# A change to a kernel

A Trainium2 kernel in Tile for eight cores. Each change is traced through the code before it is run; then its result is given, and at the end why.

## The inputs

From the reference program:

~~~python
kernel_name = 'mk_seq_preln_d1_jaxref_r8_11cc29'
~~~

The reference program's inputs, by name, type and shape, before any split over the cores:

~~~text
L0_attn_x: bfloat16 [4, 256, 512]
L0_attn_in_proj_w: bfloat16 [18560, 512]
L0_attn_conv_w: bfloat16 [10240, 1, 4]
L0_attn_conv_b: bfloat16 [10240]
L0_attn_dt_bias: bfloat16 [128]
L0_attn_A_log: bfloat16 [128]
L0_attn_D: bfloat16 [128]
L0_attn_norm_w: bfloat16 [8192]
L0_attn_out_proj_w: bfloat16 [512, 8192]
L0_ffn_w1: bfloat16 [1792, 512]
L0_ffn_w1_scale: bfloat16 [14, 4]
L0_ffn_w3: bfloat16 [1792, 512]
L0_ffn_w3_scale: bfloat16 [14, 4]
L0_ffn_w2: bfloat16 [512, 1792]
L0_ffn_w2_scale: bfloat16 [4, 14]
~~~

## The kernel

This version passes the check below.

~~~python
import numpy as np
import ml_dtypes
import concourse.bass as bass
import concourse.tile as tile
from concourse import mybir
BF = mybir.dt.bfloat16
F32 = mybir.dt.float32
ACT = mybir.ActivationFunctionType
ALU = mybir.AluOpType
ENG = mybir.EngineType
GROUPS = [list(range(8))]
def input_shard_spec():
    ab = ("core_a", "core_b")
    abh = ("core_a", "core_b", "hbm")
    return {
        "L0_attn_dt_bias": (abh,),
        "L0_attn_A_log": (abh,),
        "L0_attn_D": (abh,),
        "L0_attn_norm_w": (abh,),
        "L0_attn_out_proj_w": (None, abh),
        "L0_ffn_w1": ("hbm", ab),
        "L0_ffn_w1_scale": ("hbm", ab),
        "L0_ffn_w3": ("hbm", ab),
        "L0_ffn_w3_scale": ("hbm", ab),
        "L0_ffn_w2": (ab, "hbm"),
        "L0_ffn_w2_scale": (ab, "hbm"),
    }
def kernel(tc, ins, outs):
    from contextlib import ExitStack
    nc = tc.nc
    V, S, PE, G, SY = nc.vector, nc.scalar, nc.tensor, nc.gpsimd, nc.sync
    x = ins["L0_attn_x"].rearrange("b (z p) d -> p (b z) d", p=128)
    w_in = ins["L0_attn_in_proj_w"]
    out = outs[0]
    es = ExitStack()
    with es:
        cst = es.enter_context(tc.tile_pool(name="cst", bufs=1))
        wk = es.enter_context(tc.tile_pool(name="wk", bufs=2))
        dr = es.enter_context(tc.tile_pool(name="dr", bufs=1, space=bass.MemoryType.DRAM))
        ps = es.enter_context(tc.tile_pool(name="ps", bufs=1, space=bass.MemoryType.PSUM))
        es.enter_context(tc.manual_schedule(engines={ENG.Activation, ENG.PE, ENG.DVE, ENG.Pool, ENG.SP}))
        cnt = {}
        def mm(shape, dt, name):
            return ps.tile(shape, dt, name=name, tag="mm", bufs=5)
        pid = nc.partition_id()
        idn = np.zeros((128, 192), dtype=np.float32)
        idn[:, 0:128] = np.eye(128)
        idn[0:64, 128:192] = np.eye(64)
        idn[64:128, 128:192] = np.eye(64)
        ident_d = nc.inline_tensor(idn.astype(ml_dtypes.bfloat16), name="ident_c")
        cm = np.zeros((128, 800), dtype=np.float32)
        cm[:, 0:128] = np.triu(np.ones((128, 128)))
        cm[0, 128:192] = 1
        cm[1, 192:256] = 1
        for r in range(8):
            for p in range(16):
                for t in range(5):
                    cm[16 * r + p, 256 + 80 * t + 16 * t + p] = 1
                for t in range(3):
                    cm[16 * r + p, 656 + 48 * t + 16 * t + p] = 1
        cm_d = nc.inline_tensor(cm.astype(ml_dtypes.bfloat16), name="cm_c")
        idf_d = nc.inline_tensor(np.eye(16, dtype=np.float32), name="idf_c")
        xa = cst.tile([128, 8, 512], BF, name="xa")
        SY.dma_start(out=xa[:, 0:2, :], in_=x[:, 0:2, :])
        idt = cst.tile([128, 192], BF, name="idt")
        G.dma_start(out=idt[:], in_=ident_d[:, :])
        ident, ident2 = idt[:, 0:128], idt[:, 128:192]
        wn = cst.tile([128, 18, 512], BF, name="wn")
        S.dma_start(out=wn[:, 0:2, :], in_=w_in[16384:18432].rearrange("(n g p) d -> g p n d", n=2, g=8)[bass.ds(pid, 1)].rearrange("g p n d -> (g p) n d"))
        wn_dt = cst.tile([16, 512], BF, name="wn_dt")
        S.dma_start(out=wn_dt[:], in_=w_in[bass.ds(pid * 16 + 18432, 16), :])
        SY.dma_start(out=xa[:, 2:4, :], in_=x[:, 2:4, :])
        cwr = cst.tile([64, 128, 4], BF, name="cwr")
        cwd = ins["L0_attn_conv_w"].rearrange("(n p) o k -> n p (o k)", p=128)
        cwh = ins["L0_attn_conv_w"].rearrange("(j a p) o k -> j a p (o k)", a=2, p=128)
        for a in range(2):
            S.dma_start(out=cwr[32 * a : 32 * a + 1], in_=cwd[bass.ds(pid + (64 + 8 * a), 1), :, :])
            S.dma_start(out=cwr[32 * a + 1 : 32 * a + 5], in_=cwh[bass.ds(pid * 4, 4), a])
        rows = cst.tile([20, 128], BF, name="rows")
        V.memset(rows[:], 0.0)
        cb = ins["L0_attn_conv_b"]
        G.dma_start(out=rows[8:10, :], in_=cb[8192:10240].rearrange("(a g q) -> g a q", a=2, g=8)[bass.ds(pid, 1)].rearrange("g a q -> (g a) q"))
        G.dma_start(out=rows[10:18, :], in_=cb.rearrange("(n p) -> n p", p=128)[bass.ds(pid * 8, 8), :])
        for i, nm in enumerate(("dt_bias", "A_log")):
            G.dma_start(out=rows[18 + i : 19 + i, 0:16], in_=ins[f"L0_attn_{nm}"].rearrange("(o h) -> o h", o=1))
        G.dma_start(out=rows[0:8, :], in_=ins["L0_attn_norm_w"].rearrange("(n p) -> n p", p=128))
        def ld_w(t0, n, base):
            SY.dma_start(out=wn[:, t0 : t0 + n, :], in_=w_in[bass.ds(pid * 1024 + base, 128 * n), :].rearrange("(n p) d -> p n d", p=128))
        ld_w(2, 2, 8192)
        ld_w(4, 2, 8192 + 256)
        ld_w(6, 2, 8192 + 512)
        ld_w(8, 2, 8192 + 768)
        ld_w(10, 4, 0)
        ld_w(14, 4, 512)
        cmt = cst.tile([128, 800], BF, name="cmt")
        SY.dma_start(out=cmt[:], in_=cm_d[:, :])
        SY.dma_start(out=xa[:, 4:8, :], in_=x[:, 4:8, :])
        d28 = cst.tile([2, 8], BF, name="d28")
        SY.dma_start(out=d28[:], in_=ins["L0_attn_D"].rearrange("(c h) -> h c", h=2))
        idf = cst.tile([16, 16], F32, name="idf")
        SY.dma_start(out=idf[:], in_=idf_d[:, :])
        nhalf = cst.tile([128, 1], F32, name="nhalf")
        G.memset(nhalf[:], -0.5)
        zer = cst.tile([128, 256], BF, name="zer")
        V.memset(zer[:], 1.0)
        ones = cst.tile([128, 1], BF, name="ones")
        G.memset(ones[:], 1.0)
        hps = [cst.tile([128, 2, 260], BF, name=f"hp{i}") for i in range(5)]
        for t in hps:
            G.memset(t[:, :, 0:4], 0.0)
        wdtT = cst.tile([128, 4, 16], BF, name="wdtT")
        def rsqrt_eps(dst, src, mul):
            n, p = dst.shape[1], dst.shape[0]
            tmp = wk.tile([128, 8], F32, name="rs_tmp", bufs=3)
            V.tensor_scalar(out=tmp[0:p, 0:n], in0=src, scalar1=mul, scalar2=1e-5, op0=ALU.mult, op1=ALU.add)
            G.tensor_tensor(out=dst, in0=tmp[0:p, 0:n], in1=nhalf[0:p, 0:1].to_broadcast([p, n]), op=ALU.pow)
        xnT, lnst = {}, {}
        def stat_z(b, z):
            if z == 0:
                lnst[b] = (wk.tile([128, 2, 2], F32, name="mv"), wk.tile([128, 2], F32, name="ln_rs"))
            mv, rs = lnst[b]
            st = wk.tile([128, 6], F32, name="bn_st")
            V.bn_stats(out=st[:], in_=xa[:, 2 * b + z, :])
            V.bn_aggr(out=mv[:, z, :], in_=st[:])
            if z == 1:
                rsqrt_eps(rs[:], mv[:, :, 1], 1.0)
        def ln_stat(b):
            stat_z(b, 0)
            stat_z(b, 1)
        xns = {}
        def ln_n(b):
            mv, rs = lnst[b]
            xns[b] = []
            for z in range(2):
                xn = wk.tile([128, 512], BF, name="xn")
                V.tensor_scalar(out=xn[:], in0=xa[:, 2 * b + z, :], scalar1=mv[:, z, 0:1], scalar2=rs[:, z : z + 1], op0=ALU.subtract, op1=ALU.mult)
                xns[b].append(xn)
        def ln_t(b):
            xT = wk.tile([128, 4, 256], BF, name="xT", bufs=3)
            pt = mm([128, 4, 256], BF, "ptx")
            for z in range(2):
                for k in range(4):
                    PE.transpose(pt[:, k, 128 * z : 128 * z + 128], xns[b][z][:, 128 * k : 128 * k + 128], ident)
            if b % 2:
                S.copy(out=xT[:], in_=pt[:])
            else:
                V.tensor_copy(out=xT[:], in_=pt[:])
            xnT[b] = xT
        WT = cst.tile([128, 4, 2304], BF, name="WT")
        def wtrans(e2, eng):
            pt = mm([128, 4, 256], BF, "ptw")
            for k in range(4):
                for e in range(2):
                    if e2 < 5:
                        o_ = pt[:, k, :].rearrange("p (e a q) -> p a e q", e=2, a=2)[:, e]
                    else:
                        o_ = pt[:, k, 128 * e : 128 * e + 128]
                    PE.transpose(o_, wn[:, 2 * e2 + e, 128 * k : 128 * k + 128], ident)
            if eng is S:
                S.copy(out=WT[:, :, 256 * e2 : 256 * e2 + 256], in_=pt[:])
            else:
                V.tensor_copy(out=WT[:, :, 256 * e2 : 256 * e2 + 256], in_=pt[:])
        warm = mm([128, 256], F32, "warm")
        for i in range(30):
            PE.matmul(warm[:], lhsT=zer[:, 0:128], rhs=zer[:], start=True, stop=True)
        stat_z(0, 0)
        stat_z(0, 1)
        stat_z(1, 0)
        ln_n(0)
        stat_z(1, 1)
        wtrans(0, S)
        ln_t(0)
        ptd = mm([128, 4, 16], BF, "ptd")
        for k in range(4):
            PE.transpose(ptd[:, k, :], wn_dt[:, 128 * k : 128 * k + 128], idt[0:16, 0:16])
        V.tensor_copy(out=wdtT[:], in_=ptd[:])
        wtrans(1, V)
        ptr = mm([128, 68], BF, "ptr")
        for k in range(4):
            for a in range(2):
                for e in range(2):
                    c0 = 20 + 12 * k + 6 * e
                    PE.transpose(ptr[64 * a : 64 * a + 64, c0 : c0 + 5], cwr[32 * a : 32 * a + 5, 64 * e : 64 * e + 64, k], idt[32 * a : 32 * a + 5, 32 * a : 32 * a + 5])
        PE.transpose(ptr[:, 0:20], rows[:], idt[0:20, 0:20])
        par = cst.tile([128, 68], F32, name="par")
        V.tensor_copy(out=par[:, 0:20], in_=ptr[:, 0:20])
        V.tensor_copy(out=par[:, 20:68].rearrange("p (n j) -> p n j", j=6)[:, :, 0:5], in_=ptr[:, 20:68].rearrange("p (n j) -> p n j", j=6)[:, :, 0:5])
        dgw = cst.tile([128, 10, 4, 64], BF, name="dgw")
        def mk_dgw(c):
            V.tensor_tensor(out=dgw[:, c], in0=ident2.unsqueeze(1).to_broadcast([128, 4, 64]),
                            in1=par[:, 20 + 6 * (c % 2) + c // 2 : 68 : 12].unsqueeze(2).to_broadcast([128, 4, 64]), op=ALU.mult)
        Acol = cst.tile([16, 1], F32, name="Acol")
        S.activation(Acol[:], par[0:16, 19:20], ACT.Exp)
        V.tensor_scalar(out=Acol[:], in0=Acol[:], scalar1=-1.0, scalar2=None, op0=ALU.mult)
        tri = cmt[:, 0:128]
        dtts, asums, Acs, ads, ALs = {}, {}, {}, {}, {}
        def dt_mm(b):
            pd = mm([16, 256], F32, "pd")
            for k in range(4):
                PE.matmul(pd[:], lhsT=wdtT[:, k, :], rhs=xnT[b][:, k, :], start=(k == 0), stop=(k == 3))
            dt_ = wk.tile([16, 256], F32, name="dt_", bufs=2)
            S.activation(dt_[:], pd[:], ACT.Softplus, bias=par[0:16, 18:19])
            Acs[b] = dt_
        def dt_a(b):
            dt_ = Acs[b]
            V.tensor_scalar(out=dt_[:], in0=dt_[:], scalar1=0.0, scalar2=100.0, op0=ALU.max, op1=ALU.min)
            dtb = wk.tile([16, 256], BF, name="dtb", bufs=2)
            V.tensor_copy(out=dtb[:], in_=dt_[:])
            V.tensor_scalar(out=dt_[:], in0=dt_[:], scalar1=Acol[:, 0:1], scalar2=None, op0=ALU.mult)
            Ac = wk.tile([16, 256], F32, name="Ac", bufs=2)
            V.tensor_tensor_scan(out=Ac[:], data0=zer[0:16, :], data1=dt_[:], initial=0.0, op0=ALU.mult, op1=ALU.add)
            ad = dr.tile([16, 256], F32, name=f"ad{b}")
            SY.dma_start(out=ad[:], in_=Ac[:])
            ads[b] = ad
            Acs[b] = (dtb, Ac)
        def dt_b(b):
            dtb, Ac = Acs[b]
            pdt = mm([128, 2, 16], BF, "pdt")
            pas = mm([128, 2, 16], F32, "pas")
            for tb in range(2):
                PE.transpose(pdt[:, tb, :], dtb[:, 128 * tb : 128 * tb + 128], idt[0:16, 0:16])
            for tb in range(2):
                PE.transpose(pas[:, tb, :], Ac[:, 128 * tb : 128 * tb + 128], idf[:])
            dtt = wk.tile([128, 2, 16], BF, name="dtt")
            V.tensor_copy(out=dtt[:], in_=pdt[:])
            dtts[b] = dtt
            asum = wk.tile([128, 2, 16], F32, name="asum")
            V.tensor_copy(out=asum[:], in_=pas[:])
            asums[b] = asum
        def al_dma(b):
            ALs[b] = []
            for q in range(2):
                al = cst.tile([128, 8, 256], F32, name=f"AL{q}_{b}", tag=f"AL{q}")
                SY.dma_start(out=al[:], in_=ads[b][8 * q : 8 * q + 8, :].partition_broadcast(128))
                ALs[b].append(al)
        hsTs, sgs, xchs = {}, {}, {}
        hpb = {}
        def proj(b, c0):
            pp = mm([128, 2, 256], F32, "pp")
            for i in range(2):
                c = c0 + i
                for k in range(4):
                    PE.matmul(pp[:, i, :], lhsT=WT[:, k, 128 * c : 128 * c + 128], rhs=xnT[b][:, k, :], start=(k == 0 and i == 0), stop=(k == 3), skip_group_check=True)
            return pp
        def a_proj(b, j):
            pp = proj(b, 2 * j)
            hp = hps[cnt.setdefault("hp", 0) % 5]
            cnt["hp"] += 1
            hpb[j] = hp
            if b == 0 and j % 2 == 0:
                V.tensor_copy(out=hp[:, :, 4:260], in_=pp[:])
            else:
                S.copy(out=hp[:, :, 4:260], in_=pp[:])
        def a_conv(b, js):
            hsT = hsTs[b]
            pcs = [ps.tile([128, 2, 256], F32, name=f"pc{a}", tag=f"pc{a}", bufs=1) for a in range(2)]
            for i, j in enumerate(js):
                for k in range(4):
                    for e in range(2):
                        for a in range(2):
                            PE.matmul(pcs[a][64 * e : 64 * e + 64, i, :], lhsT=dgw[64 * a : 64 * a + 64, 2 * j + e, k, :],
                                      rhs=hpb[j][64 * a : 64 * a + 64, e, 1 + k : 257 + k], start=(k == 0 and i == 0), stop=(k == 3), skip_group_check=True)
            for i, j in enumerate(js):
                for a in range(2):
                    c = 2 * j + a
                    S.activation(hsT[:, c, :], pcs[a][:, i, :], ACT.Silu, bias=par[:, 8 + c : 9 + c])
        gps = {}
        def g_proj(b, j):
            gps[j] = proj(b, 10 + 2 * j)
        def g_silu(b, j):
            pp = gps.pop(j)
            S.activation(sgs[b][:, 2 * j : 2 * j + 2, :], pp[:], ACT.Silu)
        def xch_half(b, z):
            if z == 0:
                xchs[b] = wk.tile([128, 2, 16, 64], BF, name="xch", bufs=2)
            xch = xchs[b]
            pt = mm([128, 16, 64], BF, "ptx2")
            ptf = pt[:].rearrange("p h d -> p (h d)")
            for c in range(8):
                PE.transpose(ptf[:, 128 * c : 128 * c + 128], hsTs[b][:, 2 + c, 128 * z : 128 * z + 128], ident)
            V.tensor_tensor(out=xch[:, z], in0=pt[:], in1=dtts[b][:, z, :].unsqueeze(2).to_broadcast([128, 16, 64]), op=ALU.mult)
        def a_thunks(b):
            hsTs[b] = wk.tile([128, 10, 256], BF, name="hsT")
            sgs[b] = wk.tile([128, 8, 256], BF, name="sg")
            d = {f"P{j}": (lambda j=j: a_proj(b, j)) for j in range(5)}
            d.update(C01=lambda: a_conv(b, (0, 1)), C23=lambda: a_conv(b, (2, 3)), C4=lambda: a_conv(b, (4,)))
            d.update({f"GP{j}": (lambda j=j: g_proj(b, j)) for j in range(4)})
            d.update({f"GS{j}": (lambda j=j: g_silu(b, j)) for j in range(4)})
            d.update({f"G{j}": (lambda j=j: (g_proj(b, j), g_silu(b, j))) for j in range(4)})
            d.update({f"X{z}": (lambda z=z: xch_half(b, z)) for z in range(2)})
            return d
        def go(d, names):
            for n_ in names.split():
                d[n_]()
        M0s, M1s = {}, {}
        def e_thunks(b):
            hsT = hsTs[b]
            d = {}
            cb0 = wk.tile([128, 256], BF, name="cb0")
            cb1 = wk.tile([128, 128], BF, name="cb1")
            if b == 3:
                big = cst.tile([128, 8, 256], BF, name="big", tag="WT")
                M0 = [F2X[:, 7168:9216].rearrange("p (h l) -> p h l", h=8), big]
                M1 = [wk.tile([128, 8, 128], BF, name="M1l", tag="xT", bufs=3) for q in range(2)]
            else:
                M0 = [wk.tile([128, 8, 256], BF, name="M0", bufs=2) for _ in range(2)]
                M1 = [wk.tile([128, 8, 128], BF, name="M1", bufs=2) for _ in range(2)]
            M0s[b], M1s[b] = M0, M1
            asum = asums[b]
            Ds = {}
            def cb():
                pcb = mm([128, 384], F32, "pcb")
                PE.matmul(pcb[:, 0:256], lhsT=hsT[:, 0, 0:128], rhs=hsT[:, 1, :], start=True, stop=True, skip_group_check=True)
                PE.matmul(pcb[:, 256:384], lhsT=hsT[:, 0, 128:256], rhs=hsT[:, 1, 128:256], start=False, stop=True, skip_group_check=True)
                V.tensor_tensor(out=cb0[:, 0:128], in0=pcb[:, 0:128], in1=tri, op=ALU.mult)
                V.tensor_copy(out=cb0[:, 128:256], in_=pcb[:, 128:256])
                V.tensor_tensor(out=cb1[:], in0=pcb[:, 256:384], in1=tri, op=ALU.mult)
            def sub(u):
                if u > 5:
                    return
                q, i = divmod(u, 3)
                l0, sb = (0 if i == 0 else 128), (1 if i == 2 else 0)
                Ds[u] = wk.tile([128, 8, 128], F32, name="Dt", bufs=4)
                D = Ds[u]
                G.tensor_tensor(out=D[:], in0=ALs[b][q][:, :, l0 : l0 + 128],
                                in1=asum[:, sb, 8 * q : 8 * q + 8].unsqueeze(2).to_broadcast([128, 8, 128]), op=ALU.subtract)
            def mul(o_, c_, w):
                V.tensor_tensor(out=o_, in0=o_, in1=c_.unsqueeze(1).to_broadcast([128, 8, w]), op=ALU.mult)
            def clamp(u):
                V.tensor_scalar(out=Ds[u][:], in0=Ds[u][:], scalar1=0.0, scalar2=None, op0=ALU.min)
            def e_(u):
                q, i = divmod(u, 3)
                o_ = (M0[q][:, :, 0:128], M0[q][:, :, 128:256], M1[q][:])[i]
                S.activation(o_, Ds[u][:], ACT.Exp)
                if b < 3:
                    sub(u + 4)
            d["CB"] = cb
            d.update({f"D{u}": (lambda u=u: sub(u)) for u in range(6)})
            d.update({f"K{u}": (lambda u=u: clamp(u)) for u in (0, 2, 3, 5)})
            for q in range(2):
                d[f"M0{q}"] = lambda q=q: mul(M0[q][:], cb0[:], 256)
                d[f"M1{q}"] = lambda q=q: mul(M1[q][:], cb1[:], 128)
            d.update({f"E{u}": (lambda u=u: e_(u)) for u in range(6)})
            return d
        A = {0: a_thunks(0)}
        a0 = A[0]
        mk_dgw(0)
        mk_dgw(1)
        dt_mm(0)
        go(a0, "P0")
        ln_n(1)
        dt_a(0)
        wtrans(2, S)
        wtrans(3, V)
        ln_t(1)
        mk_dgw(2)
        mk_dgw(3)
        go(a0, "P1")
        dt_mm(1)
        go(a0, "P2")
        dt_b(0)
        al_dma(0)
        E = {0: e_thunks(0)}
        go(E[0], "D0 D1 D2 D3")
        wtrans(4, S)
        go(a0, "C01")
        mk_dgw(4)
        mk_dgw(5)
        wtrans(5, V)
        go(a0, "P3")
        mk_dgw(6)
        mk_dgw(7)
        go(a0, "P4")
        dt_a(1)
        wtrans(6, S)
        go(a0, "C23")
        mk_dgw(8)
        mk_dgw(9)
        go(a0, "G0")
        wtrans(7, V)
        ln_stat(2)
        go(E[0], "K0")
        go(a0, "G1 C4")
        wtrans(8, S)
        go(E[0], "K2")
        dt_b(1)
        ln_stat(3)
        ln_n(2)
        go(a0, "G2 G3")
        won = cst.tile([128, 4, 1024], BF, name="won")
        SY.dma_start(out=won[:], in_=ins["L0_attn_out_proj_w"].rearrange("(n p) i -> p n i", p=128))
        w1a = cst.tile([128, 4, 128], BF, name="w1a")
        w1b = cst.tile([128, 3, 128], BF, name="w1b")
        w3n = cst.tile([128, 7, 128], BF, name="w3n")
        w2n = cst.tile([128, 7, 128], BF, name="w2n")
        w1v = ins["L0_ffn_w1"].rearrange("(n p) d -> p n d", p=128)
        SY.dma_start(out=w1a[:], in_=w1v[:, 0:4, :])
        SY.dma_start(out=w1b[:], in_=w1v[:, 4:7, :])
        SY.dma_start(out=w3n[:], in_=ins["L0_ffn_w3"].rearrange("(n p) d -> p n d", p=128))
        SY.dma_start(out=w2n[:], in_=ins["L0_ffn_w2"].rearrange("o (n f) -> o n f", n=7))
        scl = cst.tile([128, 3, 7], BF, name="scl")
        for i, nm in enumerate(("w1", "w3", "w2")):
            SY.dma_start(out=scl[:, i, :], in_=ins[f"L0_ffn_{nm}_scale"].rearrange("a b -> (a b)").partition_broadcast(128))
        NT, T0 = (5, 3), (0, 5)
        xo = [cst.tile([16 * NT[h], 512], BF, name=f"xo{h}") for h in range(2)]
        xr = ins["L0_attn_x"].rearrange("b (z r p) d -> (b z) r p d", z=2, r=8)
        for t in range(8):
            h, u = (0, t) if t < 5 else (1, t - 5)
            SY.dma_start(out=xo[h][16 * u : 16 * u + 16, :], in_=xr[t, bass.ds(pid, 1), :, :].rearrange("r p d -> (r p) d"))
        pdc = mm([128, 8], F32, "pdc")
        PE.matmul(pdc[:], lhsT=cmt[0:2, 128:256], rhs=d28[:], start=True, stop=True)
        dcol = cst.tile([128, 8], F32, name="dcol")
        V.tensor_copy(out=dcol[:], in_=pdc[:])
        dgD = cst.tile([128, 8, 128], BF, name="dgD")
        WoT = cst.tile([128, 8, 512], BF, name="WoT")
        F3 = cst.tile([128, 8, 896], BF, name="F3")
        F2X = cst.tile([128, 9216], BF, name="F2X", tag="wn")
        F2 = F2X[:, 0:7168].rearrange("p (r f) -> p r f", r=8)
        fl = lambda t: t[:].rearrange("p j f -> p (j f)")
        def prep_wo(c):
            pt = mm([128, 512], BF, "pto")
            for o in range(4):
                PE.transpose(pt[:, 128 * o : 128 * o + 128], won[:, o, 128 * c : 128 * c + 128], ident)
            if c >= 6:
                S.activation(WoT[:, c, :], pt[:], ACT.Copy, scale=par[:, c : c + 1])
            else:
                V.tensor_scalar(out=WoT[:, c, :], in0=pt[:], scalar1=par[:, c : c + 1], scalar2=None, op0=ALU.mult)
        def prep_dgd(c0, c1):
            for c in range(c0, c1):
                G.tensor_scalar(out=dgD[:, c, :], in0=ident, scalar1=dcol[:, c : c + 1], scalar2=None, op0=ALU.mult)
        def prep_t(i):
            pt = mm([128, 7, 128], BF, "ptf")
            srcs = ((w1a, 0, 4), (w1b, 4, 7)) if i == 0 else (((w3n, w2n)[i - 1], 0, 7),)
            for t, j0, j1 in srcs:
                for j in range(j0, j1):
                    PE.transpose(pt[:, j, :], t[:, j - j0, :], ident)
            for t, j0, j1 in srcs:
                V.tensor_tensor(out=t[:], in0=pt[:, j0:j1, :], in1=scl[:, i, j0:j1].unsqueeze(2).to_broadcast([128, j1 - j0, 128]), op=ALU.mult)
        F1 = []
        def gather(*pairs):
            with tc.collective(replica_groups=GROUPS, shared_outs=[p[0] for p in pairs], sems=1) as cc:
                (recv,) = cc.sems
                n = sum(cc.remote_dma_broadcast_einops(d_, fl(t), remote_sem=recv, repeat="R p f -> S p R f") for d_, t in pairs)
                cc.wait_inc(recv, n, acquire=[p[0] for p in pairs])
        def prep_f32():
            gather((F3[:], w3n), (F2, w2n))
        def prep_f1():
            F1.append(cst.tile([128, 8, 512], BF, name="F1a", tag="xa"))
            F1.append(cst.tile([128, 8, 384], BF, name="F1b", tag="won"))
            gather((F1[0][:], w1a), (F1[1][:], w1b))
        yrs = {}
        def y_thunks(b):
            hsT, sg, xch = hsTs[b], sgs[b], xchs[b]
            M0, M1 = M0s[b], M1s[b]
            g = sg
            pss = ps.tile([128, 2], F32, name="pss", tag="pss", bufs=1)
            def ss_mm(cp, g2):
                for i in range(2):
                    c = 2 * cp + i
                    for tb in range(2):
                        PE.matmul(pss[:, tb : tb + 1], lhsT=g2[:, i, 128 * tb : 128 * tb + 128], rhs=ones[:], start=(c == 0 and tb == 0), stop=(c == 7), skip_group_check=True)
            g2s = {}
            def y_(cp):
                if b == 2 and cp < 2:
                    py = mm([128, 2, 256], F32, "py")
                else:
                    py = ps.tile([128, 2, 256], F32, name="py", tag=f"pc{cp % 2}", bufs=1)
                pe_d = b >= 2
                for i in range(2 if pe_d else 0):
                    c = 2 * cp + i
                    for hh in range(2):
                        PE.matmul(py[64 * hh : 64 * hh + 64, i, :], lhsT=dgD[:, c, 64 * hh : 64 * hh + 64], rhs=hsT[:, 2 + c, :], start=(i == 0), stop=False, skip_group_check=True)
                for i in range(2):
                    c = 2 * cp + i
                    for hh in range(2):
                        h = 2 * c + hh
                        PE.matmul(py[64 * hh : 64 * hh + 64, i, :], lhsT=xch[:, 0, h, :], rhs=M0[h // 8][:, h % 8, :], start=(not pe_d and i == 0), stop=False, skip_group_check=True)
                    for hh in range(2):
                        h = 2 * c + hh
                        PE.matmul(py[64 * hh : 64 * hh + 64, i, 128:256], lhsT=xch[:, 1, h, :], rhs=M1[h // 8][:, h % 8, :], start=False, stop=(i == 1), skip_group_check=True)
                gc = g[:, 2 * cp : 2 * cp + 2, :]
                if pe_d:
                    V.tensor_tensor(out=gc, in0=py[:], in1=sg[:, 2 * cp : 2 * cp + 2, :], op=ALU.mult)
                else:
                    yd = wk.tile([128, 2, 256], BF, name="yd", bufs=1)
                    for i in range(2):
                        c = 2 * cp + i
                        V.scalar_tensor_tensor(out=yd[:, i, :], in0=hsT[:, 2 + c, :], scalar=dcol[:, c : c + 1], in1=py[:, i, :], op0=ALU.mult, op1=ALU.add)
                    V.tensor_tensor(out=gc, in0=yd[:], in1=sg[:, 2 * cp : 2 * cp + 2, :], op=ALU.mult)
                g2 = wk.tile([128, 2, 256], BF, name="g2", bufs=2)
                (G if (b == 2 and cp > 1) or (b == 3 and cp < 3) else V).tensor_tensor(out=g2[:], in0=gc, in1=gc, op=ALU.mult)
                g2s[cp] = g2
            ysend = wk.tile([128, 2, 512], BF, name="ysend", bufs=1)
            rstd = wk.tile([128, 2], F32, name="rstd")
            def s_(cp):
                ss_mm(cp, g2s[cp])
                if cp == 3:
                    rsqrt_eps(rstd[:], pss[:], 1.0 / 1024.0)
            def o_(tb, c0=0, c1=8):
                if c0 == 0:
                    pos[tb] = mm([128, 512], F32, "po")
                for c in range(c0, c1):
                    PE.matmul(pos[tb][:], lhsT=g[:, c, 128 * tb : 128 * tb + 128], rhs=WoT[:, c, :], start=(c == 0), stop=(c == 7))
            def v_(tb):
                if b >= 2:
                    S.activation(ysend[:, tb, :], pos[tb][:], ACT.Copy, scale=rstd[:, tb : tb + 1])
                    return
                V.tensor_scalar(out=ysend[:, tb, :], in0=pos[tb][:], scalar1=rstd[:, tb : tb + 1], scalar2=None, op0=ALU.mult)
            def send():
                yrt = cst.tile([128, 2, 512], BF, name=f"yr{b}")
                yr = yrt[:]
                with tc.collective(replica_groups=GROUPS, shared_outs=[yr], sems=1) as cc:
                    (recv,) = cc.sems
                    inc = cc.remote_dma_broadcast_einops(
                        yr.rearrange("q z f -> q (z f)").rearrange_multi_partition("(R p) f -> R p f", R=8),
                        ysend[:].rearrange("q z f -> q (z f)").rearrange_multi_partition("(S p) f -> S p f", S=8),
                        remote_sem=recv, rearrange="R S p f -> S R p f")
                    cc.wait_inc(recv, inc, acquire=[yr])
                yrs[b] = yr
            d = {f"Y{i}": (lambda i=i: y_(i)) for i in range(4)}
            d.update({f"S{i}": (lambda i=i: s_(i)) for i in range(4)})
            pos = {}
            d.update({f"O{i}": (lambda i=i: o_(i)) for i in range(2)})
            d.update({f"O{i}{z}": (lambda i=i, z=z: o_(i, 4 * z, 4 * z + 4)) for i in range(2) for z in range(2)})
            d.update({f"V{i}": (lambda i=i: v_(i)) for i in range(2)})
            d["SEND"] = send
            return d
        osl = out.rearrange("b (z r p) d -> (b z) p r d", z=2, r=8)
        def ffn_gen(part):
            nt = NT[part]
            T = 16 * nt
            px = mm([T, 512], F32, "px")
            PE.matmul(px[:], lhsT=idt[0:T, 0:T], rhs=xo[part][:], start=True, stop=False)
            for u in range(nt):
                t = T0[part] + u
                c0 = (256, 656)[part] + T * u
                PE.matmul(px[:], lhsT=cmt[:, c0 : c0 + T], rhs=yrs[t // 2][:, t % 2, :], start=False, stop=(u == nt - 1))
            yield
            st = wk.tile([128, 6], F32, name="bn_st")
            V.bn_stats(out=st[0:T], in_=px[:])
            mv = wk.tile([128, 2], F32, name="mv2")
            V.bn_aggr(out=mv[0:T], in_=st[0:T])
            rs = wk.tile([128, 2], F32, name="ln_rs")
            rsqrt_eps(rs[0:T, 0:1], mv[0:T, 1:2], 1.0)
            x2 = cst.tile([128, 512], F32, name="x2a", tag="AL1") if part == 0 else wk.tile([128, 512], F32, name="x2b", bufs=1)
            S.copy(out=x2[0:T], in_=px[:])
            yield
            xn = wk.tile([128, 512], BF, name="xn")
            V.tensor_scalar(out=xn[0:T], in0=x2[0:T], scalar1=mv[0:T, 0:1], scalar2=rs[0:T, 0:1], op0=ALU.subtract, op1=ALU.mult)
            yield
            ptx = mm([128, 4, T], BF, "ptx")
            for k in range(4):
                PE.transpose(ptx[:, k, :], xn[0:T, 128 * k : 128 * k + 128], idt[0:T, 0:T])
            x2T = wk.tile([128, 4, T], BF, name=f"x2T{part}", bufs=1)
            V.tensor_copy(out=x2T[:], in_=ptx[:])
            yield
            hT = wk.tile([128, 14, T], BF, name=f"hT{part}", tag=f"hT{part % 2}", bufs=1)
            for (a0, a1) in (((0, 5), (5, 10), (10, 14)), ((0, 7), (7, 14)))[part]:
                n = a1 - a0
                pg = mm([128, n, T], F32, "pg")
                pu = mm([128, n, T], F32, "pu")
                for p_ in (pg, pu):
                    for j in range(n):
                        fh, fj = divmod(a0 + j, 7)
                        for k in range(4):
                            if p_ is pu:
                                lw = F3[:, 2 * k + fh, 128 * fj : 128 * fj + 128]
                            elif fj < 4:
                                lw = F1[0][:, 2 * k + fh, 128 * fj : 128 * fj + 128]
                            else:
                                lw = F1[1][:, 2 * k + fh, 128 * (fj - 4) : 128 * (fj - 4) + 128]
                            PE.matmul(p_[:, j, :], lhsT=lw, rhs=x2T[:, k, :], start=(j == 0 and k == 0), stop=(k == 3), skip_group_check=True)
                sgl = wk.tile([128, 512], BF, name="sgl")
                sv = sgl[:, 0 : n * T].rearrange("p (n t) -> p n t", n=n)
                S.activation(sv, pg[:], ACT.Silu)
                V.tensor_tensor(out=hT[:, a0:a1, :], in0=pu[:], in1=sv, op=ALU.mult)
                yield
            om = cst.tile([T, 512], BF, name=f"om{part}", tag=("wn_dt", "cwr")[part % 2])
            pf = mm([128, 4, T], F32, "pf")
            def pf_mm(f0, f1):
                for o in range(4):
                    for fb in range(f0, f1):
                        PE.matmul(pf[:, o, :], lhsT=F2[:, 2 * o + fb // 7, 128 * (fb % 7) : 128 * (fb % 7) + 128], rhs=hT[:, fb, :], start=(o == 0 and fb == 0), stop=(fb == 13), skip_group_check=True)
            pf_mm(0, a0)
            yield
            pf_mm(a0, 14)
            yT = wk.tile([128, 4, T], BF, name=f"yT{part}", bufs=1)
            V.tensor_copy(out=yT[:], in_=pf[:])
            yield
            pfo = mm([T, 512], F32, "pfo")
            for o in range(4):
                PE.matmul(pfo[:, 128 * o : 128 * o + 128], lhsT=yT[:, o, :], rhs=ident, start=(o == 0), stop=True, skip_group_check=True)
            V.tensor_tensor(out=om[:], in0=pfo[:], in1=x2[0:T], op=ALU.add)
            oall = cst.tile([T, 8, 512], BF, name=f"oall{part}", tag=("WT", "AL0")[part])
            with tc.collective(replica_groups=GROUPS, shared_outs=[oall[:]], sems=1) as cc:
                (recv,) = cc.sems
                inc = cc.remote_dma_broadcast_einops(oall[:], om[:], remote_sem=recv, repeat="R p f -> S p R f")
                cc.wait_inc(recv, inc, acquire=[oall[:]])
            for u in range(nt):
                (S if part and u == 1 else SY).dma_start(out=osl[T0[part] + u], in_=oall[16 * u : 16 * u + 16, :, :])
            yield
        def seq(names, *ds):
            for n_ in names.split():
                for d in ds:
                    if n_ in d:
                        d[n_]()
                        break
                else:
                    raise KeyError(n_)
        wo = {f"W{c}": (lambda c=c: prep_wo(c)) for c in range(8)}
        wo.update({f"F{i}": (lambda i=i: prep_t(i)) for i in range(3)})
        A[1] = a_thunks(1)
        misc = {"N3": lambda: ln_n(3), "T2": lambda: ln_t(2), "T3": lambda: ln_t(3)}
        seq("CB P0 K3 X0 E0 P1 X1 E1 T2 P2 W0 E2 M00 P3 W1 E3 W2 P4 K5 E4 M10 W3 N3 E5", misc, {k_: a0[k_] for k_ in ("X0", "X1")}, E[0], A[1], wo)
        al_dma(1)
        E[1] = e_thunks(1)
        seq("D0 C01 W4 G0 D1 T3 G1 W5 CB D2 C23", A[1], E[1], wo, misc)
        seq("M01 M11", E[0])
        seq("K0 G2 F1 C4 D3 F2 G3 X0 K2 X1 K3", A[1], E[1], wo, misc)
        prep_f32()
        dt_mm(2)
        dt_mm(3)
        ffn = [ffn_gen(p) for p in range(2)]
        def nx(p, n=1):
            for _ in range(n):
                next(ffn[p], None)
        for b in (1, 2):
            A[b + 1] = a_thunks(b + 1)
            ex = dict(wo)
            ex["AL"] = lambda: al_dma(b + 1)
            ex["DG0"] = lambda: prep_dgd(0, 4)
            ex["DG1"] = lambda: prep_dgd(4, 8)
            ex["A2"] = lambda: dt_a(2)
            Yb = y_thunks(b - 1)
            if b == 1:
                seq("Y0 E0 P0 Y1 E1 A2 P1 AL DG0 Y2 W6 E2 P2 S0", A[2], E[1], Yb, ex)
                seq("M00 Y3 W7 E3 P3 S1 DG1 K5 M10 E4 P4", A[2], E[1], Yb, ex)
                dt_b(2)
                E[2] = e_thunks(2)
                seq("GP0 O0 S2 S3 V0 E5 O1 V1 GS0 C01", A[2], E[1], Yb, ex)
                go(E[2], "D0 D1")
                go(Yb, "SEND")
                go(E[1], "M01 M11")
                seq("G1 F0 C23 CB", A[2], E[2], wo)
                dt_a(3)
                seq("D2 D3 K0 GP2 C4 GS2", A[2], E[2], wo)
                dt_b(3)
                seq("K2 G3 X0 K3 X1", A[2], E[2], wo)
                prep_f1()
            else:
                seq("Y0 E0 P0 Y1 E1 P1 AL Y2 E2 P2 S0 M00 Y3 E3 P3 S1 K5 E4 P4 GP0 E5 M10", A[3], E[2], Yb, ex)
                E[3] = e_thunks(3)
                go(E[3], "D0 D1")
                go(Yb, "O0 S2 S3")
                go(E[3], "K0 E0 E1")
                go(Yb, "O1")
                Y2 = y_thunks(2)
                go(Y2, "Y0 Y1")
                go(E[3], "D2")
                go(A[3], "C01")
                go(E[2], "M01 M11")
                go(Yb, "V0 V1")
                go(E[3], "D3 D4")
                go(Yb, "SEND")
                seq("GS0 G1 C23 D5 K2 CB GP2 C4 GS2 M00 K3 K5 G3 X0 Y2 X1 Y3", A[3], E[3], Y2)
        go(E[3], "E2 E3 E4 E5 M10 M01")
        go(Y2, "S0 O00 S1 O10 S2 O01 S3 V0 O11 V1 SEND")
        go(E[3], "M11")
        tl = wk.tile([1, 1], F32, name="tl", bufs=1)
        S.activation(tl[:], zer[0:1, 0:1], ACT.Silu)
        Y3 = y_thunks(3)
        go(Y3, "Y0 Y1 Y2 Y3 S0 O00 S1")
        nx(0, 2)
        go(Y3, "O10 S2")
        go(Y3, "S3")
        nx(0)
        go(Y3, "O01")
        nx(0)
        go(Y3, "O11 V0 V1 SEND")
        nx(0, 2)
        nx(1, 3)
        nx(0, 2)
        nx(1)
        nx(0)
        nx(1)
        nx(0)
        nx(1, 9)
~~~

## The check

Each version is built for the chip and then run in the instruction-level simulator with its race detector on. The run must end, and the outputs must be finite and agree with the reference within bounds. A version can fail by a data race, a semaphore race, a deadlock, NaN or inf, wrong values, a read of memory that it has not written, or a refusal by the build. The simulator fills memory that was never written with NaN and refuses most reads of bytes that still belong to an earlier tile. Tile gives a tile its slot at its first write; tiles of one tag take their slots in the order in which the code first writes them, while other ready work may be reordered; a deadlock over slots is found when the kernel is built.

## Change 1, to the kernel above

~~~diff
--- before.py
+++ after.py
@@ -141,7 +141,7 @@
             for z in range(2):
                 for k in range(4):
                     PE.transpose(pt[:, k, 128 * z : 128 * z + 128], xns[b][z][:, 128 * k : 128 * k + 128], ident)
-            if b % 2:
+            if b == 1:
                 S.copy(out=xT[:], in_=pt[:])
             else:
                 V.tensor_copy(out=xT[:], in_=pt[:])
@@ -253,13 +253,20 @@
                 S.copy(out=hp[:, :, 4:260], in_=pp[:])
         def a_conv(b, js):
             hsT = hsTs[b]
-            pcs = [ps.tile([128, 2, 256], F32, name=f"pc{a}", tag=f"pc{a}", bufs=1) for a in range(2)]
+            one = b > 0 and js == (4,)
+            if one:
+                t4 = mm([128, 2, 256], F32, "pc4")
+                pcs = [t4[:, a : a + 1, :] for a in range(2)]
+            elif b > 0 and js == (2, 3):
+                pcs = [mm([128, 2, 256], F32, f"pcm{a}") for a in range(2)]
+            else:
+                pcs = [ps.tile([128, 2, 256], F32, name=f"pc{a}", tag=f"pc{a}", bufs=1) for a in range(2)]
             for i, j in enumerate(js):
                 for k in range(4):
                     for e in range(2):
                         for a in range(2):
                             PE.matmul(pcs[a][64 * e : 64 * e + 64, i, :], lhsT=dgw[64 * a : 64 * a + 64, 2 * j + e, k, :],
-                                      rhs=hpb[j][64 * a : 64 * a + 64, e, 1 + k : 257 + k], start=(k == 0 and i == 0), stop=(k == 3), skip_group_check=True)
+                                      rhs=hpb[j][64 * a : 64 * a + 64, e, 1 + k : 257 + k], start=(k == 0 and i == 0 and not (one and a)), stop=(k == 3), skip_group_check=True)
             for i, j in enumerate(js):
                 for a in range(2):
                     c = 2 * j + a
@@ -614,9 +621,9 @@
         seq("CB P0 K3 X0 E0 P1 X1 E1 T2 P2 W0 E2 M00 P3 W1 E3 W2 P4 K5 E4 M10 W3 N3 E5", misc, {k_: a0[k_] for k_ in ("X0", "X1")}, E[0], A[1], wo)
         al_dma(1)
         E[1] = e_thunks(1)
-        seq("D0 C01 W4 G0 D1 T3 G1 W5 CB D2 C23", A[1], E[1], wo, misc)
+        seq("D0 C01 W4 D1 W5 T3 F1 G0 G1 CB C23 C4 D2", A[1], E[1], wo, misc)
         seq("M01 M11", E[0])
-        seq("K0 G2 F1 C4 D3 F2 G3 X0 K2 X1 K3", A[1], E[1], wo, misc)
+        seq("K0 F2 G2 D3 G3 X0 K2 X1 K3", A[1], E[1], wo, misc)
         prep_f32()
         dt_mm(2)
         dt_mm(3)
@@ -633,22 +640,21 @@
             ex["A2"] = lambda: dt_a(2)
             Yb = y_thunks(b - 1)
             if b == 1:
-                seq("Y0 E0 P0 Y1 E1 A2 P1 AL DG0 Y2 W6 E2 P2 S0", A[2], E[1], Yb, ex)
-                seq("M00 Y3 W7 E3 P3 S1 DG1 K5 M10 E4 P4", A[2], E[1], Yb, ex)
+                seq("Y0 Y1 E0 P0 E1 P1 A2 AL DG0 W6 E2 P2 S0 Y2 Y3 W7 E3 P3 S1 DG1 M00 K5 M10 E4 P4", A[2], E[1], Yb, ex)
                 dt_b(2)
                 E[2] = e_thunks(2)
-                seq("GP0 O0 S2 S3 V0 E5 O1 V1 GS0 C01", A[2], E[1], Yb, ex)
+                seq("GP0 O0 S2 S3 V0 E5 O1 V1 GS0 C01 C23 C4", A[2], E[1], Yb, ex)
                 go(E[2], "D0 D1")
                 go(Yb, "SEND")
                 go(E[1], "M01 M11")
-                seq("G1 F0 C23 CB", A[2], E[2], wo)
+                seq("G1 CB F0", A[2], E[2], wo)
                 dt_a(3)
-                seq("D2 D3 K0 GP2 C4 GS2", A[2], E[2], wo)
+                seq("D2 D3 K0 G2 K2 G3", A[2], E[2], wo)
                 dt_b(3)
-                seq("K2 G3 X0 K3 X1", A[2], E[2], wo)
+                seq("X0 K3 X1", A[2], E[2], wo)
                 prep_f1()
             else:
-                seq("Y0 E0 P0 Y1 E1 P1 AL Y2 E2 P2 S0 M00 Y3 E3 P3 S1 K5 E4 P4 GP0 E5 M10", A[3], E[2], Yb, ex)
+                seq("Y0 Y1 E0 P0 E1 P1 AL E2 P2 S0 Y2 Y3 E3 P3 S1 M00 K5 E4 P4 GP0 E5 M10", A[3], E[2], Yb, ex)
                 E[3] = e_thunks(3)
                 go(E[3], "D0 D1")
                 go(Yb, "O0 S2 S3")
@@ -657,12 +663,12 @@
                 Y2 = y_thunks(2)
                 go(Y2, "Y0 Y1")
                 go(E[3], "D2")
-                go(A[3], "C01")
+                go(A[3], "GS0 C01 C23 C4")
+                go(Yb, "V0 V1")
                 go(E[2], "M01 M11")
-                go(Yb, "V0 V1")
                 go(E[3], "D3 D4")
                 go(Yb, "SEND")
-                seq("GS0 G1 C23 D5 K2 CB GP2 C4 GS2 M00 K3 K5 G3 X0 Y2 X1 Y3", A[3], E[3], Y2)
+                seq("G1 D5 K2 CB G2 M00 K3 K5 G3 X0 X1 Y2 Y3", A[3], E[3], Y2)
         go(E[3], "E2 E3 E4 E5 M10 M01")
         go(Y2, "S0 O00 S1 O10 S2 O01 S3 V0 O11 V1 SEND")
         go(E[3], "M11")
~~~

### Trace

1. Hunks in order.
 - `ln_t`: the xT copy goes to S only for b == 1, so b == 3 moves to V.
 - `a_conv`, tiles: for b > 0, `(2, 3)` takes two "mm" tiles and `(4,)` takes one "mm" tile `t4`, split by column half for a = 0, 1. Otherwise pc0/pc1 stay.
 - `a_conv`, matmul: start is dropped for a = 1 in the `one` case.
 - b = 1 sequence: T3, F1, C23 and C4 move earlier; T3, F1 and F2 shift against the G thunks.
 - Loop b == 1: Y0 and Y1 are pulled together before E0, and Y2 and Y3 after S0. C23 and C4 follow C01; G2 replaces GP2/GS2.
 - Loop b == 2: the same pairing. GS0, C23 and C4 come before V0 V1, and X1 comes before Y2.

2. xT copy for b = 3. `V.tensor_copy(out=xT[:], in_=pt[:])` reads one PSUM input and writes bf16 SBUF, as b = 0 and 2 do. The slot is the fourth xT of three, so it reuses b = 0's. Readers of `xnT[0]` (dt_mm, P and G thunks of a0) all precede it in PE order. `ln_n(3)` ran as N3 in the preceding seq, so `xns[3]` exists.

3. `(2, 3)` conv on "mm". Each tile is [128, 2, 256] F32 = 2048 bytes, one bank. `pcs[0]` and `pcs[1]` are separate live tiles, so a = 0 and a = 1 have different banks, as pc0/pc1 had. Start falls on k = 0, i = 0 per e and per bank. For i = 1, k = 0 the columns 256..511 have clear bits, so they are overwritten. Numerically sound.

4. `(4,)` conv, accumulation bits. The list has one element, so i = 0. First trip k = 0, e = 0, a = 0: start is true, output partitions 0..63, columns 0..255. This clears the whole bank's bits on quadrants 0 and 1. Next, a = 1: start is false, same partitions, columns 256..511, bits clear, overwrite. e = 1 repeats this on quadrants 2 and 3. For k = 1..3 every matmul accumulates onto set bits. Middle trip k = 2: no start anywhere. Last trip k = 3, e = 1, a = 1: stop. The sums come out right if the writes land in order; no second start clears a sibling's bits.

5. `(4,)` conv, row tiles. The operands are `lhsT=dgw[64 * a : 64 * a + 64, ...]` and `rhs=hpb[j][64 * a : 64 * a + 64, ...]`. For a = 0 the contraction uses rows 0..63 of the array, for a = 1 rows 64..127: two row tiles of one mode (64 rows by 64 columns). Both write `pcs[a][64 * e : 64 * e + 64, i, :]`, the same two quadrants for a given e. In the old code those were pc0 and pc1, two banks. Here both are slices of `t4`, one bank.

6. Does something order the a = 0 write before the a = 1 write? They are neighbours on the PE queue with no wait. The Trainium skill's PSUM page says different row tiles may not access one PSUM bank at once, that software must synchronise them, and that two TensorE writes from different row tiles of one mode into one bank × quadrant raise PSUM_COLLISION. The tensor-engine page has matmuls on distinct row groups running concurrently, about 4 ns apart; issue order therefore does not keep the writes apart. Each streams 256 columns, so they overlap for nearly their whole span. Disjoint columns do not help, since the collision is by bank × quadrant. Tile gives two TensorE instructions queue order only and does not cover row tiles. Nothing in the loop closes this: k = 0..3 by e = 0, 1 gives eight such neighbouring pairs; the a = 1 to next a = 0 neighbours change e (different quadrants there).

7. Where first met? `one` needs b > 0, so b = 0's `C4` still uses pc0/pc1. The first occurrence is A[1]'s C4 in `"D0 C01 W4 D1 W5 T3 F1 G0 G1 CB C23 C4 D2"`; it recurs for b = 2 and 3. Could the passing `ptr` transposes show the same pattern tolerated? There, row starts 0 and 32 write partitions 0..63 and 64..127, different quadrants. The following `rows` transpose has a different tile shape (128 output columns rather than 64), so it is not the same-mode case.

8. Could a slot cycle come first at build? g2 has two slots. In the new b = 1 order Y0 and Y1 fill both, S0 frees one before Y2, and Y3's g2 on V waits for S1 on PE. PE before S1 holds Y3, W7 and P3, whose copies are on S: W7 has c >= 6 and P3 has b = 2. S needs E3, whose K3 clamp ran earlier, and its M0[1] slot is freed by Y2/Y3 on PE. No edge returns to V behind that g2, so it resolves. Y2's py on pc0 waits for Y0's V reads, which precede it.

9. mm in the b = 2 loop: GP0, po0, po1 and Y2's two py tiles fill five. C23 needs two: GS0 now precedes and frees GP0's; the py tiles are freed by multiplies already issued on V. Even with po0's slot taken instead, V0 on DVE depends only on earlier PE, V and G work, not on C23. No cycle.

10. Remaining moves. CB reads hsT rows 0 and 1, written by C01 before it. X0 and X1 follow C4, which fills rows 8 and 9. C23/C4 read `hpb` of the same b, before the next P thunks overwrite it. E[2]'s M01/M11 still precede Y2/Y3 of Y2. F1 and F2 precede `prep_f32`; F0 precedes `prep_f1`. GP2/GS2 are only folded into G2. These hold.

11. Weighing: accumulation bits, slots and thunk order survive. The one unclosed place is `t4`, where two row tiles write one bank × quadrant with nothing between them, certain on each run of C4 for b = 1, 2, 3. The forecast is a PSUM bank conflict reported by the race detector; the residual doubt is whether the checker models conflicts between row tiles of one engine.

Verdict before the run: it fails with a data race (chance of passing: 22 in 100).

### Result

The version failed with a data race.

~~~text
concourse.bass_interp.WorkerRaceCondition: Worker process crashed during simulation: 1 (exit code 1), 2 (exit code 1), 3 (exit code 1), 4 (exit code 1), 5 (exit code 1), 6 (exit code 1), 7 (exit code 1), 8 (exit code 1)
Worker 1 raised bass_rust.PsumBankConflict: PSUM bank conflict (core 0): PE WRITE(pc4_976) and the earlier PE WRITE(pc4_976) both use PSUM bank 4, partitions 0-31, and nothing orders them: the earlier instruction is PE instruction #988 and engine PE is only synchronized with PE instructions through #902. PSUM collision: two Tensor Engine matmuls from different row tiles (stationary operands at SBUF partitions 0 and 64, tiling mode 64x64) write the same PSUM bank quadrant (partitions 0-63 and 0-63) without ordering. The PE array runs different row tiles of one tiling mode concurrently; on trn2  [cut]
Prior Instruction I-977 :  PE Matmult wait:S[Activation_88]>=41 out=[dt.float32@pc4_976_set:[[512, 64], [1, 256]]] in=[dt.bfloat16@hp4_158_set+1:[[520, 64], [1, 256]], dt.bfloat16@dgw_281_set+2048:[[2560, 64], [1, 64]]] start_tensor_calc=True stop_tensor_calc=False tile_size=(64, 64) tile_position=(0, 0) ldweights=False  layer=timed_kernel
Current Instruction I-978 :  PE Matmult out=[dt.float32@pc4_976_set+256:[[512, 64], [1, 256]]] in=[dt.bfloat16@hp4_158_set+33281:[[520, 64], [1, 256]], dt.bfloat16@dgw_281_set+165888:[[2560, 64], [1, 64]]] start_tensor_calc=False stop_tensor_calc=False tile_size=(64, 64) tile_position=(64, 0) ldweights=False  layer=timed_kernel
Prior Instruction Traceback:
File "kernel.py", line 624, in kernel
seq("D0 C01 W4 D1 W5 T3 F1 G0 G1 CB C23 C4 D2", A[1], E[1], wo, misc)
File "kernel.py", line 613, in seq
d[n_]()
File "kernel.py", line 293, in <lambda>
d.update(C01=lambda: a_conv(b, (0, 1)), C23=lambda: a_conv(b, (2, 3)), C4=lambda: 
~~~

## Trying a fix

Step 6 found it: in `pc4_976`, PE instructions I-977 (row tile at partition 0) and I-978 (row tile at partition 64) write PSUM bank 4, partitions 0-63, unordered. `C4` needs a separate bank per `a`, each with its own start; two "mm" tiles keep it off pc0/pc1.

~~~diff
--- before.py
+++ after.py
@@ -254,9 +254,5 @@
         def a_conv(b, js):
             hsT = hsTs[b]
-            one = b > 0 and js == (4,)
-            if one:
-                t4 = mm([128, 2, 256], F32, "pc4")
-                pcs = [t4[:, a : a + 1, :] for a in range(2)]
-            elif b > 0 and js == (2, 3):
+            if b > 0 and js != (0, 1):
                 pcs = [mm([128, 2, 256], F32, f"pcm{a}") for a in range(2)]
             else:
@@ -267,5 +263,5 @@
                         for a in range(2):
                             PE.matmul(pcs[a][64 * e : 64 * e + 64, i, :], lhsT=dgw[64 * a : 64 * a + 64, 2 * j + e, k, :],
-                                      rhs=hpb[j][64 * a : 64 * a + 64, e, 1 + k : 257 + k], start=(k == 0 and i == 0 and not (one and a)), stop=(k == 3), skip_group_check=True)
+                                      rhs=hpb[j][64 * a : 64 * a + 64, e, 1 + k : 257 + k], start=(k == 0 and i == 0), stop=(k == 3), skip_group_check=True)
             for i, j in enumerate(js):
                 for a in range(2):
~~~

Each row tile of `C4` now writes its own bank, and each bank's quadrants get their own start at k = 0. PSUM stays at eight banks. The new risk is one more "mm" slot per `C4`: in the b == 2 loop, two `po` tiles are still live, which leaves three slots for two tiles. `V0` and `V1` do not depend on `C4`, so no cycle appears. A later fault that the first one hid is the remaining doubt. Chance of passing: 86 in 100.

The patched version passed the check.

The run confirms that separate banks close the conflict and that the extra "mm" slot brings no deadlock; the patched version was not run on a chip. This is a cure: each row tile writes its own bank, with no order added. The try's count of three slots for two tiles left out `C23`: in the b == 2 loop its two "mm" tiles come just before the two of `C4`, so at least one of `C4`'s tiles must reuse a slot that the Silu reads of a `C23` tile, or `V0` or `V1`, have freed. None of these reads depends on `C4`. The patch gives up the one bank that `t4` saved, while `C4` for b > 0 stays off pc0/pc1 and the reordered sequences remain. The change's other hunks passed only together, so none is proven alone.

## Why change 1 failed

The rule that decides the case comes from the Trainium skill's PSUM page: different row tiles of one mode may not write one bank × quadrant unordered. Before the change, pc0 and pc1 were separate tiles, hence separate banks, for a = 0 and a = 1.

The hazard is real on a chip: that page records error 1004 at four or more fp32 columns per matmul, and each of these writes has 256. This kernel on a chip: not run.

The trace in hindsight. The forecast was right. Steps 5 and 6 decided it, and step 7 placed the first occurrence in A[1]'s C4, which the traceback confirms.

These counts hold: eight a = 0/a = 1 pairs (4 k by 2 e), and GP0, two po and two py tiles filling the five mm slots.

Step 9 counted C23's two mm tiles but left out C4's `t4`, which follows them. The patched version asks for two tiles there and still builds, so that gap hid no slot cycle.

The first result settles step 11's doubt whether the checker models row tiles of one engine. It stopped at b = 1; the collisions that `t4` would bring for b = 2 and 3 were not reached.

To carry over. When two PSUM tiles are merged into one to save a bank, check whether matmuls writing it take their operands from different partition ranges: different row tiles of one mode need different banks or quadrants, or ordering, even when their columns are disjoint and the accumulation bits work out.
